# Edge-weight split and the one-hot matmuls that build the adjacency windows, moved from float32 to float32r pairs

A Trainium2 kernel in raw Bass, reviewed for correctness before it was run.

## The reference

~~~python
import numpy as np
import jax
import jax.numpy as jnp
def _softmax(x, axis=-1):
    return jax.nn.softmax(x, axis=axis)
def _gelu(x):
    return jax.nn.gelu(x, approximate=True)
def _silu(x):
    return jax.nn.silu(x)
def _sigmoid(x):
    return jax.nn.sigmoid(x)
def _layernorm(x, axis=-1, eps=1e-05):
    m = jnp.mean(x, axis=axis, keepdims=True)
    v = jnp.var(x, axis=axis, keepdims=True)
    return (x - m) / jnp.sqrt(v + eps)
def _scatter_add(tgt, idx, src, axis=0):
    return tgt.at[idx].add(src)
def _segment_sum(src, seg, n):
    return jax.ops.segment_sum(src, seg, n)
kernel_name = 'mk_gps_d1_gnn_r8_17e58e'
def setup_inputs(seed: int=0):
    np.random.seed(seed)
    _w = jnp.asarray
    def _rec_inputs():
        import jax
        import jax.numpy as jnp
        _gk = jax.random.key(seed)
        x = -6.415e-05 + 1 * jax.random.normal(jax.random.fold_in(_gk, 1), (1250, 512), jnp.float32)
        _s = jax.random.randint(jax.random.fold_in(_gk, 2), (10000,), 0, 1250, jnp.int32)
        _d = jax.random.randint(jax.random.fold_in(_gk, 3), (10000,), 0, 1250, jnp.int32)
        _loop = jnp.arange(1250, dtype=jnp.int32)
        src = jnp.concatenate([_s, _d, _loop])
        dst = jnp.concatenate([_d, _s, _loop])
        _o = jnp.argsort(dst, stable=True)
        src = src[_o]
        dst = dst[_o]
        edge_weight = -0.00121341 + 0.998923 * jax.random.normal(jax.random.fold_in(_gk, 12), (21250,), jnp.float32)
        return (x, src, dst, edge_weight)
    x, src, dst, edge_weight = _rec_inputs()
    def _L0_gnn_setup():
        import jax, jax.numpy as jnp
        import numpy as np
        N = 2500
        E = 25000
        D = 512
        H = 512
        def _layernorm(x, gamma, beta, eps=1e-05):
            mu = jnp.mean(x, axis=-1, keepdims=True)
            var = jnp.mean((x - mu) ** 2, axis=-1, keepdims=True)
            return (x - mu) * jax.lax.rsqrt(var + eps) * gamma + beta
        key = jax.random.key(seed)
        ks = jax.random.split(key, 12)
        s = 0.02
        return {'source_features': jax.random.normal(ks[0], (N, D), jnp.float32), 'weighting_gate': jax.random.normal(ks[1], (E,), jnp.float32), 'rel_pair_idx': jax.random.randint(ks[2], (E, 2), 0, N, dtype=jnp.int32), 'Wm': jax.random.normal(ks[3], (D, D // 2), jnp.float32) * s, 'bm': jnp.zeros((D // 2,), jnp.float32), 'W1': jax.random.normal(ks[4], (D, D // 4), jnp.float32) * s, 'b1': jnp.zeros((D // 4,), jnp.float32), 'gamma': jnp.ones((D // 4,), jnp.float32), 'beta': jnp.zeros((D // 4,), jnp.float32), 'W2': jax.random.normal(ks[5], (D // 4, H), jnp.float32) * s, 'b2': jnp.zeros((H,), jnp.float32)}
    _L0_gnn_all = _L0_gnn_setup()
    _L0_gnn_in = {k: v for k, v in _L0_gnn_all.items() if k in ('Wm', 'bm', 'W1', 'b1', 'gamma', 'beta', 'W2', 'b2')}
    del _L0_gnn_all
    def _L0_mix_setup():
        import jax, jax.numpy as jnp
        import numpy as np
        DIM, HEADS, DIM_HEAD = (512, 8, 64)
        key = jax.random.key(seed)
        ks = jax.random.split(key, 9)
        B, T = (4, 512)
        s = 1.0 / np.sqrt(DIM)
        x = jax.random.normal(ks[0], (B, T, DIM), dtype=jnp.float32)
        Wq = jax.random.uniform(ks[1], (DIM, DIM), jnp.float32, -s, s)
        Wk = jax.random.uniform(ks[2], (DIM, DIM), jnp.float32, -s, s)
        Wv = jax.random.uniform(ks[3], (DIM, DIM), jnp.float32, -s, s)
        Wp = jax.random.uniform(ks[4], (DIM, DIM), jnp.float32, -s, s)
        bq = jax.random.uniform(ks[5], (DIM,), jnp.float32, -s, s)
        bk = jax.random.uniform(ks[6], (DIM,), jnp.float32, -s, s)
        bv = jax.random.uniform(ks[7], (DIM,), jnp.float32, -s, s)
        bp = jax.random.uniform(ks[8], (DIM,), jnp.float32, -s, s)
        return {'x': x, 'Wq': Wq, 'bq': bq, 'Wk': Wk, 'bk': bk, 'Wv': Wv, 'bv': bv, 'Wp': Wp, 'bp': bp}
    _L0_mix_all = _L0_mix_setup()
    _L0_mix_in = {k: v for k, v in _L0_mix_all.items() if k in ('Wq', 'bq', 'Wk', 'bk', 'Wv', 'bv', 'Wp', 'bp')}
    del _L0_mix_all
    def _L0_ffn_setup():
        import jax, jax.numpy as jnp
        import numpy as np
        B, S, D, F, E = (4, 256, 512, 256, 8)
        key = jax.random.key(seed)
        k = jax.random.split(key, 5)
        x = jax.random.normal(k[0], (B, S, D), dtype=jnp.float32)
        Ws = jax.random.normal(k[1], (D, E), dtype=jnp.float32) * 0.02
        bs = jnp.zeros((E,), dtype=jnp.float32)
        W1 = jax.random.normal(k[2], (E, D, F), dtype=jnp.float32) * 0.02
        b1 = jnp.zeros((E, F), dtype=jnp.float32)
        W2 = jax.random.normal(k[3], (E, F, D), dtype=jnp.float32) * 0.02
        b2 = jnp.zeros((E, D), dtype=jnp.float32)
        return {'x': x, 'Ws': Ws, 'bs': bs, 'W1': W1, 'b1': b1, 'W2': W2, 'b2': b2}
    _L0_ffn_all = _L0_ffn_setup()
    _L0_ffn_in = {k: v for k, v in _L0_ffn_all.items() if k in ('Ws', 'bs', 'W1', 'b1', 'W2', 'b2')}
    del _L0_ffn_all
    return {'x': x, 'src': src, 'dst': dst, 'edge_weight': edge_weight, 'L0_gnn_Wm': _L0_gnn_in['Wm'], 'L0_gnn_bm': _L0_gnn_in['bm'], 'L0_gnn_W1': _L0_gnn_in['W1'], 'L0_gnn_b1': _L0_gnn_in['b1'], 'L0_gnn_gamma': _L0_gnn_in['gamma'], 'L0_gnn_beta': _L0_gnn_in['beta'], 'L0_gnn_W2': _L0_gnn_in['W2'], 'L0_gnn_b2': _L0_gnn_in['b2'], 'L0_mix_Wq': _L0_mix_in['Wq'], 'L0_mix_bq': _L0_mix_in['bq'], 'L0_mix_Wk': _L0_mix_in['Wk'], 'L0_mix_bk': _L0_mix_in['bk'], 'L0_mix_Wv': _L0_mix_in['Wv'], 'L0_mix_bv': _L0_mix_in['bv'], 'L0_mix_Wp': _L0_mix_in['Wp'], 'L0_mix_bp': _L0_mix_in['bp'], 'L0_ffn_Ws': _L0_ffn_in['Ws'], 'L0_ffn_bs': _L0_ffn_in['bs'], 'L0_ffn_W1': _L0_ffn_in['W1'], 'L0_ffn_b1': _L0_ffn_in['b1'], 'L0_ffn_W2': _L0_ffn_in['W2'], 'L0_ffn_b2': _L0_ffn_in['b2']}
def reference(x, src, dst, edge_weight, L0_gnn_Wm, L0_gnn_bm, L0_gnn_W1, L0_gnn_b1, L0_gnn_gamma, L0_gnn_beta, L0_gnn_W2, L0_gnn_b2, L0_mix_Wq, L0_mix_bq, L0_mix_Wk, L0_mix_bk, L0_mix_Wv, L0_mix_bv, L0_mix_Wp, L0_mix_bp, L0_ffn_Ws, L0_ffn_bs, L0_ffn_W1, L0_ffn_b1, L0_ffn_W2, L0_ffn_b2):
    import jax
    import jax.numpy as jnp
    def _L0_gnn_ref(source_features, weighting_gate, rel_pair_idx, Wm, bm, W1, b1, gamma, beta, W2, b2):
        import jax, jax.numpy as jnp
        import numpy as np
        N = 2500
        E = 25000
        D = 512
        H = 512
        def _layernorm(x, gamma, beta, eps=1e-05):
            mu = jnp.mean(x, axis=-1, keepdims=True)
            var = jnp.mean((x - mu) ** 2, axis=-1, keepdims=True)
            return (x - mu) * jax.lax.rsqrt(var + eps) * gamma + beta
        src = rel_pair_idx[:, 0]
        dst = rel_pair_idx[:, 1]
        n_nodes = source_features.shape[0]
        m = jnp.maximum(jnp.max(weighting_gate), jnp.float32(0.0))
        exp_e = jnp.exp(weighting_gate - m)
        row_sum = jax.ops.segment_sum(exp_e, src, num_segments=n_nodes)
        atten_e = exp_e / (row_sum[src] + 1e-06)
        Mfeat = source_features @ Wm + bm
        out0 = jax.ops.segment_sum(atten_e[:, None] * Mfeat[dst], src, num_segments=n_nodes)
        out1 = jax.ops.segment_sum(atten_e[:, None] * Mfeat[src], dst, num_segments=n_nodes)
        message_feats = jnp.concatenate([out0, out1], axis=-1)
        h = message_feats @ W1 + b1
        h = jax.nn.relu(_layernorm(h, gamma, beta))
        h = jax.nn.relu(h @ W2 + b2)
        valid = (row_sum > 0)[:, None]
        return jnp.where(valid, h, jnp.float32(0.0))
    def _L0_mix_ref(x, Wq, bq, Wk, bk, Wv, bv, Wp, bp):
        import jax, jax.numpy as jnp
        import numpy as np
        DIM, HEADS, DIM_HEAD = (512, 8, 64)
        B, T, _ = x.shape
        H, D = (HEADS, DIM_HEAD)
        def proj(W, b):
            return (x @ W.T + b).reshape(B, T, H, D).transpose(0, 2, 1, 3)
        q = jax.nn.softmax(proj(Wq, bq), axis=-1)
        k = jax.nn.softmax(proj(Wk, bk), axis=-1)
        v = proj(Wv, bv)
        k_sum = k.sum(axis=2, keepdims=True)
        D_inv = 1.0 / (q * k_sum).sum(axis=-1, keepdims=True)
        context = jnp.einsum('bhtd,bhte->bhde', k, v)
        out = jnp.einsum('bhtd,bhde->bhte', q, context) * D_inv + q
        out = out.transpose(0, 2, 1, 3).reshape(B, T, H * D)
        return out @ Wp.T + bp
    def _L0_ffn_ref(x, Ws, bs, W1, b1, W2, b2):
        import jax, jax.numpy as jnp
        import numpy as np
        B, S, D, F, E = (4, 256, 512, 256, 8)
        Bb, Ss, Dd = x.shape
        xt = x.reshape(-1, Dd)
        logits = xt @ Ws + bs
        probs = jax.nn.softmax(logits, axis=-1)
        prob_max = jnp.max(probs, axis=-1)
        routes = jnp.argmax(probs, axis=-1)
        onehot = jax.nn.one_hot(routes, W1.shape[0], dtype=xt.dtype)
        def expert_ffn(w1, bb1, w2, bb2):
            h = jax.nn.gelu(xt @ w1 + bb1, approximate=False)
            return h @ w2 + bb2
        y = jax.vmap(expert_ffn)(W1, b1, W2, b2)
        out = jnp.einsum('te,etd->td', onehot, y)
        out = out * prob_max[:, None]
        return out.reshape(Bb, Ss, Dd)
    edge_index_t = jnp.stack([src, dst], axis=1)
    xn = _layernorm(x, axis=-1)
    x = x + _L0_gnn_ref(xn, edge_weight, edge_index_t, L0_gnn_Wm, L0_gnn_bm, L0_gnn_W1, L0_gnn_b1, L0_gnn_gamma, L0_gnn_beta, L0_gnn_W2, L0_gnn_b2) + _L0_mix_ref(xn[None], L0_mix_Wq, L0_mix_bq, L0_mix_Wk, L0_mix_bk, L0_mix_Wv, L0_mix_bv, L0_mix_Wp, L0_mix_bp)[0]
    x = x + _L0_ffn_ref(_layernorm(x, axis=-1)[None], L0_ffn_Ws, L0_ffn_bs, L0_ffn_W1, L0_ffn_b1, L0_ffn_W2, L0_ffn_b2)[0]
    return x
_drawn_inputs = setup_inputs
def setup_inputs(seed=0):
    import zlib
    import numpy as np
    out = dict(_drawn_inputs(seed))
    spreads = {'L0_gnn_bm': (0.0, 0.1),
     'L0_gnn_b1': (0.0, 0.1),
     'L0_gnn_gamma': (1.0, 0.6),
     'L0_gnn_beta': (0.0, 0.689),
     'L0_gnn_b2': (0.0, 0.1),
     'L0_ffn_bs': (0.0, 0.596),
     'L0_ffn_b1': (0.0, 0.8),
     'L0_ffn_b2': (0.0, 0.349)}
    factors = {'L0_mix_Wq': 4.397,
     'L0_mix_bq': 8.0,
     'L0_mix_Wk': 8.0,
     'L0_mix_bk': 8.0,
     'L0_mix_Wv': 6.047,
     'L0_mix_bv': 3.788,
     'L0_ffn_W1': 3.132,
     'L0_ffn_W2': 2.941}
    for name, (base, spread) in spreads.items():
        noise = np.random.default_rng([zlib.crc32(name.encode()), seed]).standard_normal(out[name].shape)
        drawn = base * np.exp(spread * noise) if base else spread * noise
        out[name] = jnp.asarray(drawn.astype(out[name].dtype))
    for name, factor in factors.items():
        out[name] = (out[name] * factor).astype(out[name].dtype)
    return out
~~~

## The kernel before

This version passed the check below.

Parts that the change does not touch are left out, as marked.

~~~python
from contextlib import ExitStack
import numpy as np
import concourse.bass as bass
import concourse.mybir as mybir
F32 = mybir.dt.float32
I32 = mybir.dt.int32
F16 = mybir.dt.float16
F32R = mybir.dt.float32r
ALU = mybir.AluOpType
ACT = mybir.ActivationFunctionType
X = mybir.AxisListType.X
N, D, NE = 1250, 512, 21250
TP, NT = 125, 10
KD = D // 128
H, DH = 8, 64
MD, GH = D // 2, D // 4
E, F = 8, 256
KF = F // 128
EC = NE // TP
CH = 128
NC = (N + E * (CH - 1)) // CH
RING = 8
PADID = 2000
W_ROW = D + 4
R_P, R_RS, R_NM = D, D + 1, D + 2
LN_EPS = 1e-5
WIN = 250
NW = N // WIN
AW = WIN + 1
NB = NT * NW
GC = 10
NG = EC // GC
NCH = (NE + NB * (CH - 1)) // CH
SLOTS = NCH * CH
RW = 4
DIV = 1049
BATCH = 16
RB = 6
WB0, WBANKS, IDLE_IN, IDLE_OUT = 2, 4, 6, 7
TRASH, SPARE = NB * AW, 4
HALF = 112
RUN_UP = 12
CONSTS, CW = {}, 0
for _n, _w in (("ident", 128), ("ones", 128), ("cols", WIN), ("buck", NB), ("chunks", 2), ("trash", 1),
               ("tag", NT), ("prefer", NT * E), ("chunk", NC * E), ("eps", 1)):
    CONSTS[_n] = (CW, _w)
    CW += _w
HALVES, HW = {}, 0
for _n, _w in (("ones", TP), ("before", TP), ("strip", 2 * (NG + 1)), ("upto", NG)):
    HALVES[_n] = (HW, _w)
    HW += _w
BIAS, BW = {}, 0
# ... lines 53 to 56 left out
SMALL, SW = {}, 0
# ... lines 58 to 60 left out
FOLD, FW = {}, 0
# ... lines 62 to 64 left out
REGION = 41184
WN = 3 * D
WP = WN + MD
LOTS = [(2 * i, min(2 * i + 2, NG)) for i in range((NG + 1) // 2)]
def build(nc, x, edge_src, edge_dst, edge_w, consts, halves, biases, small, fold, wqkv, wp, bvt, w1f, w2f, b2f, out):
    with ExitStack() as ctx:
        def sb(name, shape, dt=F32):
            return ctx.enter_context(nc.sbuf_tensor(name, shape, dt))
        def sem(name):
            return ctx.enter_context(nc.semaphore(name))
        slots = nc.dram_tensor("slots", [SLOTS, RW], F32).ap()
        x1_rows = nc.dram_tensor("x1_rows", [N, W_ROW], F32).ap()
# ... lines 77 to 83 left out
        xn = sb("xn", [TP, 2, D])
        def const(name):
            a, w = CONSTS[name]
            return cst[:, a:a + w]
        def half(name):
            a, w = HALVES[name]
            return hlf[:, a:a + w]
        def bias(name):
            a, w = BIAS[name]
            return bia[0:TP, a:a + w]
# ... lines 94 to 104 left out
        q_sb = place("q_sb", 20480, [TP, NT, D])
        k_sb = place("k_sb", 25600, [TP, 2, D])
        v_sb = place("v_sb", 26624, [TP, 2, KD, 129])
        xT_hi = place("xT_hi", 27656, [128, 2, KD, TP], F32R)
        xT_lo = place("xT_lo", 28656, [128, 2, KD, TP], F32R)
        msg = place("msg", 29656, [TP, NT, MD])
        fld = place("fld", 29656, [128, FW])
        wp_raw = place("wp_raw", 32216, [128, KD, D])
        wp_hi = place("wp_hi", 34264, [128, KD, D], F32R)
        wp_lo = place("wp_lo", 36312, [128, KD, D], F32R)
        qT = place("qT", 0, [128, KD, N])
        ao = k_sb
        E0 = 34264
        hot = place("hot", E0, [TP, EC, NB], F16)
        record = place("record", E0 + 4256, [TP, EC, RW])
        src_i = place("src_i", E0 + 4936, [TP, EC], I32)
        dst_i = place("dst_i", E0 + 5112, [TP, EC], I32)
        wraw = place("wraw", E0 + 5288, [TP, EC])
        s_hi = place("s_hi", E0 + 5464, [TP, EC], I32)
        d_hi = place("d_hi", E0 + 5640, [TP, EC], I32)
        bucket = place("bucket", E0 + 5816, [TP, EC])
        slot_i = place("slot_i", E0 + 5992, [TP, EC], I32)
        row_i = place("row_i", E0 + 6168, [TP, EC], I32)
        picked = place("picked", E0 + 6344, [TP, GC, NB])
        of_b = place("of_b", E0 + 6344, [TP, 4, 2, NB])
        zeros = place("zeros", E0 + 6344, [128, 172])
        adj = place("adj", 0, [TP, (NB + SPARE) * AW])
        adjw = adj[:, 0:NB * AW].rearrange("p (t w n) -> p t w n", t=NT, w=NW)
        adjT = place("adjT", 13560, [TP, NT, N])
        got = place("got", 32216, [128, NCH, RW])
        s_hot = place("s_hot", 33272, [128, RB, 126])
        d_hot = place("d_hot", 34032, [128, RB, 252])
        hidc = place("hidc", 26064, [128, 2, WIN])
        hid = place("hid", 26568, [TP, 2, 2, GH])
        hidT = place("hidT", 27080, [128, 2, WIN])
        upd = place("upd", 27584, [TP, 2, D])
        x2T = place("x2T", 28608, [128, 2, KD, TP])
        w1_sb = [place("w1a", 36568, [128, KD // 2, E * F]), place("w1b", 20480, [128, KD // 2, E * F])]
        w2_hi = place("w2_hi", 0, [128, KF, E * D], F32R)
        w2_raw = place("w2_raw", 8192, [128, KF, E * D])
        w2_lo = place("w2_lo", 8192, [128, KF, E * D], F32R)
        b2_sb = place("b2_sb", 16384, [128, E * D])
        row_hot = place("row_hot", 25136, [TP, NT, CH], F16)
        chunk_tag = place("chunk_tag", 25776, [TP, NT, NC], F16)
        rec_c = rec_all[:, 0:RING * W_ROW].rearrange("p (r n) -> p r n", r=RING)
        h_sb = place("h_sb", 25864, [128, 2, F])
        hT = place("hT", 26376, [128, 2, KF, CH])
# ... lines 152 to 198 left out
        banks = ctx.enter_context(nc.psum_tensor("banks", [128, 8, 512], F32))
# ... lines 200 to 216 left out
            return a[:, i // 2, i % 2 * half:(i % 2 + 1) * half]
        w1g = fld[:, FOLD["w1g"][0]:FOLD["w1g"][0] + KD * GH].rearrange("p (a k n) -> p a k n", a=2, k=2)
        wmt = fld[:, 0:2 * D].rearrange("p (k n) -> p k n", k=2)
        bm_col = fld[:, FOLD["bm"][0]:FOLD["bm"][0] + 2]
        ld_const, ld_half, ld_edge, ld_w, ld_bias, ld_small, ld_fold = (
            sem("ld_const"), sem("ld_half"), sem("ld_edge"), sem("ld_w"), sem("ld_bias"), sem("ld_small"),
            sem("ld_fold"))
        ld_x = [sem("ld_x0"), sem("ld_x1")]
        ld_wp, ld_w1, ld_b2, ld_bias2 = sem("ld_wp"), sem("ld_w1"), sem("ld_b2"), sem("ld_bias2")
        ld_wk = [sem(f"ld_wk{k}") for k in range(KD)]
        ld_w2k = [sem(f"ld_w2k{i}") for i in range(4)]
        ld_rec = [sem(f"ld_rec{r}") for r in range(RING)]
        ld_got = sem("ld_got")
        slot_zero, slot_st, x1_st = sem("slot_zero"), sem("slot_st"), sem("x1_st")
        out_st = [sem("out_st0"), sem("out_st1")]
        zeros_set, top_col, top_row, top_val, top_bc, top_sb, w_exp = (
            sem("zeros_set"), sem("top_col"), sem("top_row"), sem("top_val"), sem("top_bc"), sem("top_sb"), sem("w_exp"))
        hot_ok, count_ps, count_ok, total_ps, first_ok, own_ok, own_ps, at_ok = (
            sem("hot_ok"), sem("count_ps"), sem("count_ok"), sem("total_ps"), sem("first_ok"), sem("own_ok"),
            sem("own_ps"), sem("at_ok"))
        pre_ps, pick_ok, lot_ok = sem("pre_ps"), sem("pick_ok"), sem("lot_ok")
        fold_ps, fold_hi, fold_ok, foldb_ok = sem("fold_ps"), sem("fold_hi"), sem("fold_ok"), sem("foldb_ok")
        w_hi_ok, w_lo_ok, xT_lo_ok, wp_hi_ok, wp_lo_ok, aoT_lo_ok = (
            sem("w_hi_ok"), sem("w_lo_ok"), sem("xT_lo_ok"), sem("wp_hi_ok"), sem("wp_lo_ok"), sem("aoT_lo_ok"))
        stat_ok, var_ok, std_ok, xn_ok, xT_ps, xT_ok = (
            sem("stat_ok"), sem("var_ok"), sem("std_ok"), sem("xn_ok"), sem("xT_ps"), sem("xT_ok"))
        q_ps, k_ps, v_ps, m_ps = sem("q_ps"), sem("k_ps"), sem("v_ps"), sem("m_ps")
        q_got, k_got, v_ok, m_ok = sem("q_got"), sem("k_got"), sem("v_ok"), sem("m_ok")
        shifted, exp_ok, soft_ok, qT_ps, qT_ok, ctx_ps, ctx_ok, ctx_ok1, ctxd_zero = (
            sem("shifted"), sem("exp_ok"), sem("soft_ok"), sem("qT_ps"), sem("qT_ok"), sem("ctx_ps"), sem("ctx_ok"),
            sem("ctx_ok1"), sem("ctxd_zero"))
        row_ps, row_ok, bp_ok = sem("row_ps"), sem("row_ok"), sem("bp_ok")
# ... lines 249 to 280 left out
        def _(sp):
# ... lines 282 to 287 left out
            sp.dma_start(hlf[:, :], halves).then_inc(ld_half, 16)
            sp.wait_ge(zeros_set, 1)
            slots_v = slots.rearrange("(p a n) k -> p a (n k)", p=128, a=5)
            sp.dma_start(slots_v, zeros[:, :].unsqueeze(1).to_broadcast([128, 5, 172])).then_inc(slot_zero, 16)
            xv = x.rearrange("(t p) d -> p t d", p=TP)
            for h in range(2):
# ... lines 294 to 303 left out
            sp.wait_ge(mix_ps, NT)
            sp.wait_ge(slot_st, 16 * EC)
            sp.dma_start(got[:, :, :], slots.rearrange("(p c) k -> p c k", p=128)).then_inc(ld_got, 16)
            sp.dma_start(w1_sb[0][:, :, :], w1f[:, 0:KD // 2, :]).then_inc(ld_w1, 16)
            sp.wait_ge(hid_ps, NW)
            for i in range(4):
                sp.dma_start(piece(w2_raw, i), piece(w2f, i)).then_inc(ld_w2k[i], 16)
            sp.dma_start(w1_sb[1][:, :, :], w1f[:, KD // 2:KD, :]).then_inc(ld_w1, 16)
            sp.dma_start(b2_sb[:, :], b2f.partition_broadcast(128)).then_inc(ld_b2, 16)
            for t in range(NT):
                sp.wait_ge(x1_ok, t + 1)
                split(sp, lambda a, b: x1_rows[t * TP + a:t * TP + b, 0:D], lambda a, b: rec[a:b, t, :], x1_st)
            sp.wait_ge(fac_ok, 1)
            sp.dma_start(x1_rows.rearrange("(t p) n -> p t n", p=TP)[:, :, D:W_ROW],
                         factors[:, :, :]).then_inc(fac_st, 16)
        @block.gpsimd
        def _(pool):
            pool.memset(zeros[:, :], 0.0).then_inc(zeros_set, 1)
            pool.wait_ge(slot_zero, 16)
            pool.wait_ge(w_exp, 1)
            for g in range(NG):
                if g == 0 or lot_of[g] != lot_of[g - 1]:
                    pool.wait_ge(lot_ok, lot_of[g] + 1)
                for c in range(g * GC, (g + 1) * GC):
                    pool.indirect_dma_start(slots, bass.IndirectOffsetOnAxis(ap=row_i[:, c:c + 1], axis=0),
                                            record[:, c, :], None).then_inc(slot_st, 16)
            pool.wait_ge(bp_ok, NT)
            for t in range(NT):
                pool.wait_ge(relu_ok, t + 1)
                pool.tensor_tensor(rec[:, t, :], rec[:, t, :], upd[:, t % 2, :], ALU.add).then_inc(x1_ok, 1)
            pool.wait_ge(w2_hi_ok, 1)
            pool.tensor_tensor(piece(w2_lo, 0), piece(w2_raw, 0), piece(w2_hi, 0), ALU.subtract).then_inc(w2_lo_ok0, 1)
            pool.wait_ge(x1_st, 32 * NT)
            pool.wait_ge(fac_st, 16)
            pool.wait_ge(id_ok, 1)
            def gather(c):
                if c >= RING:
                    pool.wait_ge(o_ok, c - RING + 1)
                pool.indirect_dma_start(rec_c[:, c % RING, :], None, x1_rows,
                                        bass.IndirectOffsetOnAxis(ap=get_i[:, c:c + 1], axis=0)
# ... lines 344 to 346 left out
            for c in range(NC):
                pool.wait_ge(o_ok, c + 1)
                pool.indirect_dma_start(out, bass.IndirectOffsetOnAxis(ap=out_i[:, c:c + 1], axis=0),
                                        o_sb[:, c % 2, :], None, bounds_check=N - 1,
                                        oob_is_err=False).then_inc(out_st[c % 2], 16)
                if c + RING < NC:
                    gather(c + RING)
            pool.wait_ge(out_st[0], 16 * ((NC + 1) // 2))
            pool.wait_ge(out_st[1], 16 * (NC // 2))
        @block.tensor
        def _(pe):
            pe.wait_ge(ld_const, 16)
            pe.wait_ge(ld_half, 16)
            pe.wait_ge(top_col, 1)
            pe.transpose(bank[3][0:1, 0:TP], top[:, 0:1], ident[0:TP, 0:TP]).then_inc(top_row, 1)
            for g in range(NG):
                pe.wait_ge(hot_ok, g // 4 + 1 if g < 16 else 4)
# ... lines 364 to 367 left out
            mm.then_inc(count_ps, 1)
            pe.wait_ge(top_val, 1)
            pe.matmul(bank[4][0:TP, 0:1], ones[0:1, 0:TP], top[0:1, 2:3], start=True, stop=True).then_inc(top_bc, 1)
            pe.wait_ge(count_ok, 1)
            pe.matmul(bank[3][0:TP, 256:256 + NB], half("ones")[0:NG + 1, :], counts[:, :],
                      start=True, stop=True).then_inc(total_ps, 1)
            def prefix(g):
                if g >= 2:
# ... lines 376 to 384 left out
                pe.matmul(p3, half("upto")[0:NG + 1, g:g + 1].to_broadcast([NG + 1, TP]),
                          counts[:, :].unsqueeze(1).to_broadcast([NG + 1, GC, NB]), start=False, stop=True,
                          skip_group_check=True).then_inc(pre_ps, 1)
            prefix(0)
            prefix(1)
# ... lines 390 to 395 left out
            mm.then_inc(fold_ps, 1)
            pe.wait_ge(top_sb, 1)
            for k in range(2):
                mm = pe.matmul(bank[4][0:TP, 0:MD].rearrange("p (a n) -> p a n", a=2),
# ... lines 400 to 521 left out
            pe.wait_ge(mix_ok, NT)
            pe.wait_ge(slot_st, 16 * EC)
            for _ in range(RUN_UP):
                pe.matmul(bank[0][:, 0:WIN], ident, const("cols"), start=True, stop=True)
            at = [pe.alloc_register(f"pe_at{i}") for i in range(2 * BATCH)]
            for c in range(NCH):
                i = c % BATCH
                if i == 0:
                    h, o = c // HALF, c % HALF
                    n = min(BATCH, NCH - c)
                    pe.load(at[0:n], at_i[h:h + 1, o:o + n])
                    pe.load(at[BATCH:BATCH + n], at_i[2 + h:3 + h, o:o + n])
                b_in = pe.snap(at[i], min_val=WB0, max_val=WB0 + WBANKS - 1)
                b_new = pe.snap(at[BATCH + i], min_val=WB0, max_val=IDLE_IN)
                if c >= WBANKS:
                    pe.wait_ge(win_ok, c - WBANKS + 1)
                pe.matmul(banks[0:TP, bass.ds(b_new, 1), AW + 1:AW + 2], ones_row, zero_col, start=True, stop=False,
                          skip_group_check=True)
                pe.wait_ge(chunk_ok, c + 1)
                pe.matmul(banks[0:TP, bass.ds(b_in, 1), 0:AW], s_hot[:, c % RB, 0:TP], d_hot[:, c % RB, 0:AW],
                          start=False, stop=True, skip_group_check=True).then_inc(chunk_ps, 1)
            def adj_turn(t, part_):
                n = 3 * t + part_
                lo, hi = (0, 4, 8)[part_], (4, 8, 10)[part_]
                if n >= 3:
                    m = n - 3
                    pe.wait_ge(turn_a if m % 2 == 0 else turn_v, m // 2 + 1)
                for j in range(lo, hi):
                    mm = pe.transpose(turn_at(n)[0:TP, (j - lo) * TP:(j - lo + 1) * TP],
                                      adjw[:, t, j // 2, j % 2 * TP:(j % 2 + 1) * TP], ident[0:TP, 0:TP])
                mm.then_inc(turn_ps, 1)
            def inward(t):
                for w in range(NW):
                    pe.matmul(hid_at(w), msg[:, t, GH:MD], adjw[:, t, w, 0:WIN], start=(t == 0),
                              stop=False, skip_group_check=True)
            pe.wait_ge(mix_ok, NT)
# ... lines 558 to 584 left out
            def hid_out(t):
# ... lines 586 to 588 left out
                pe.matmul(upd_at(t), hidT[:, t // 2 % 2, t % 2 * TP:(t % 2 + 1) * TP], little("w2g"),
                          start=True, stop=True).then_inc(upd_ps, 1)
            def x2_turn(t):
                pe.wait_ge(x2_ok, t + 1)
# ... lines 593 to 687 left out
        def _(dve):
            steps = [0]
            def own_step(ins):
                ins.then_inc(v_step, 1)
                steps[0] += 1
                dve.wait_ge(v_step, steps[0])
            dve.wait_ge(ld_edge, 64)
            dve.tensor_scalar(s_hi[:, :], src_i[:, :], float(DIV), None, ALU.mult)
            own_step(dve.tensor_scalar(d_hi[:, :], dst_i[:, :], float(DIV), None, ALU.mult))
            dve.tensor_scalar(s_hi[:, :], s_hi[:, :], 17, None, ALU.logical_shift_right)
            own_step(dve.tensor_scalar(d_hi[:, :], d_hi[:, :], 18, None, ALU.logical_shift_right))
            dve.scalar_tensor_tensor(bucket[:, :], s_hi[:, :], float(NW), d_hi[:, :], ALU.mult, ALU.add)
            dve.scalar_tensor_tensor(record[:, :, 0], s_hi[:, :], -float(TP), src_i[:, :], ALU.mult, ALU.add)
            dve.scalar_tensor_tensor(record[:, :, 1], d_hi[:, :], -float(WIN), dst_i[:, :], ALU.mult, ALU.add)
            dve.wait_ge(ld_w, 32)
            own_step(dve.tensor_reduce(top[:, 0:1], wraw[:, :], X, ALU.max))
            dve.engine_nop().then_inc(top_col, 1)
            dve.memset(record[:, :, 3], 0.0)
            dve.wait_ge(ld_const, 16)
            for i in range(4):
                a, b = 4 * GC * i, (4 * GC * (i + 1) if i < 3 else EC)
                dve.tensor_tensor(hot[:, a:b, :], const("buck")[0:TP, :].unsqueeze(1).to_broadcast([TP, b - a, NB]),
                                  bucket[:, a:b].unsqueeze(2).to_broadcast([TP, b - a, NB]),
                                  ALU.is_equal).then_inc(hot_ok, 1)
                if i == 0:
                    dve.wait_ge(top_row, 1)
                    own_step(dve.tensor_reduce(top[0:1, 1:2], bank[3][0:1, 0:TP], X, ALU.max))
                    dve.tensor_scalar(top[0:1, 2:3], top[0:1, 1:2], 0.0, -1.0, ALU.max, ALU.mult).then_inc(top_val, 1)
            dve.wait_ge(count_ps, 1)
            with nc.allow_low_precision(reason="whole numbers up to GC * TP, exact in float16"):
                dve.tensor_reduce(counts[:, :], bank[2][0:NG + 1, 0:GC * NB].rearrange("p (c b) -> p b c", c=GC), X,
                                  ALU.add).then_inc(count_ok, 1)
            dve.memset(prs[:, 2, :], 0.0)
            dve.wait_ge(top_bc, 1)
            dve.tensor_copy(top[:, 3:4], bank[4][0:TP, 0:1]).then_inc(top_sb, 1)
            dve.wait_ge(total_ps, 1)
            own_step(dve.tensor_scalar(pr_i[:, 0, :], bank[3][0:TP, 256:256 + NB], float(CH - 1), None, ALU.add))
# ... lines 725 to 728 left out
            own_step(dve.tensor_tensor(prs[0:1, 2, :], prs[0:1, 1, :], prs[0:1, 0, :], ALU.subtract))
            dve.tensor_scalar(counts[0:1, :], prs[0:1, 2, :], float(CH), None, ALU.mult).then_inc(first_ok, 1)
            def pick(g):
                dve.wait_ge(pre_ps, g + 1)
# ... lines 733 to 784 left out
            dve.wait_ge(fold_ps, 2)
            dve.tensor_copy(bias("m"), bank[4][0:TP, 0:MD]).then_inc(foldb_ok, 1)
            dve.wait_ge(own_ps, 1)
            dve.tensor_copy(at_i[:, 0:TP], bank[3][0:8, 0:TP]).then_inc(at_ok, 1)
            for k in range(KD):
                dve.wait_ge(w_hi_ok, k + 1)
                dve.tensor_tensor(w_lo[:, k, 0:WN], w_raw[:, k, :], w_hi[:, k, 0:WN], ALU.subtract).then_inc(w_lo_ok, 1)
            for i in range(2):
                dve.wait_ge(fold_hi, i + 1)
                dve.tensor_tensor(w_lo[:, 2 * i:2 * i + 2, WN:WP], bank[(5, 7)[i]][:, :].rearrange("p (k n) -> p k n", k=2),
                                  w_hi[:, 2 * i:2 * i + 2, WN:WP], ALU.subtract).then_inc(fold_ok, 1)
            dve.wait_ge(std_ok, 1)
            own_step(dve.reciprocal(rstd[:, :], std[:, :]))
            def norm(t):
                if t >= 2:
                    dve.wait_ge(xT_ps, t - 1)
                dve.tensor_scalar(xn[:, t % 2, :], rec[:, t, 0:D], mv[:, t, 0:1], rstd[:, t:t + 1],
                                  ALU.subtract, ALU.mult).then_inc(xn_ok, 1)
            def xT_split(t):
                dve.wait_ge(xT_ok, t + 1)
                dve.tensor_tensor(xT_lo[:, t % 2, :, :], bank[0][:, 0:KD * TP].rearrange("p (k n) -> p k n", k=KD),
                                  xT_hi[:, t % 2, :, :], ALU.subtract).then_inc(xT_lo_ok, 1)
            norm(0)
            norm(1)
# ... lines 809 to 813 left out
            for t in range(NT):
# ... lines 815 to 818 left out
                def shift(i, b, a, ps, got_):
                    dve.wait_ge(ps, t + 1)
                    dve.tensor_tensor(a, bank[3 + i][0:TP, :], bias(b), ALU.add).then_inc(got_, 1)
                    dve.wait_ge(got_, t + 1)
                    own_step(dve.tensor_reduce(hmax[:, i, :], heads[i], X, ALU.max))
                    dve.tensor_tensor(heads[i], heads[i], hmax[:, i, :].unsqueeze(2).to_broadcast([TP, H, DH]),
                                      ALU.subtract).then_inc(shifted, 1)
                g = 2 * t + 2
                if g < NG:
# ... lines 828 to 838 left out
                dve.wait_ge(m_ps, t + 1)
                dve.tensor_tensor(msg[:, t, :], bank[6][0:TP, 0:MD], bias("m"), ALU.add).then_inc(m_ok, 1)
                dve.wait_ge(exp_ok, 2 * t + 2)
                own_step(dve.reciprocal(hrec[:, :, :], hsum[:, :, :]))
                for i in range(2):
                    last = dve.tensor_tensor(heads[i], heads[i], hrec[:, i, :].unsqueeze(2).to_broadcast([TP, H, DH]),
                                             ALU.mult)
                last.then_inc(soft_ok, 1)
            dve.wait_ge(wp_hi_ok, 1)
            for k in range(KD):
                dve.tensor_tensor(wp_lo[:, k, :], wp_raw[:, k, :], wp_hi[:, k, :], ALU.subtract).then_inc(wp_lo_ok, 1)
            dve.wait_ge(ctx_ps, NT)
            ctx_copies(dve.tensor_copy, 0).then_inc(ctx_ok, 1)
            def aoT_split(t):
                dve.wait_ge(aoT_ok, t + 1)
                dve.tensor_tensor(xT_lo[:, t % 2, :, :], bank[5 + t % 2][:, 0:KD * TP].rearrange("p (k n) -> p k n", k=KD),
                                  xT_hi[:, t % 2, :, :], ALU.subtract).then_inc(aoT_lo_ok, 1)
            def attend(t):
                dve.wait_ge(num_ps, t + 1)
# ... lines 858 to 862 left out
                for hf in range(2):
                    last = dve.tensor_tensor(
                        ao[:, t % 2, hf * 256:(hf + 1) * 256].rearrange("p (k h d) -> p k h d", k=2, h=2),
                        num_at(t, hf)[:, :, 0:128].rearrange("p k (h d) -> p k h d", h=2),
                        rden[:, hf, :, :].unsqueeze(3).to_broadcast([TP, 2, 2, DH]), ALU.mult)
                last.then_inc(num_used, 1)
                dve.wait_ge(num_used, t + 1)
                dve.tensor_tensor(ao[:, t % 2, :], ao[:, t % 2, :], q_sb[:, t, :], ALU.add).then_inc(ao_ok, 1)
# ... lines 871 to 873 left out
            for t in range(NT):
                attend(t)
                if t == 0:
                    dve.wait_ge(row_ps, 1)
                    dve.wait_ge(ld_bias2, 16)
                    dve.tensor_tensor(bias("p"), bias("p"), bank[6][0:TP, :], ALU.add).then_inc(row_ok, 1)
                if t >= 1:
                    aoT_split(t - 1)
                if t >= 2:
                    mix_add(t - 2)
            aoT_split(NT - 1)
            dve.wait_ge(num_ps, NT)
            dve.wait_ge(m_ps, NT)
            dve.memset(adj[:, :], 0.0).then_inc(adj_zero, 1)
            mix_add(NT - 2)
            mix_add(NT - 1)
            dve.memset(d_hot[:, :, WIN:AW], 1.0)
            for t in range(NT):
                dve.wait_ge(mix_ok, t + 1)
                dve.tensor_tensor(rec[:, t, :], rec[:, t, :], bias("p"), ALU.add).then_inc(bp_ok, 1)
            dve.wait_ge(ld_got, 16)
            for c in range(NCH):
                if c >= RB:
                    dve.wait_ge(chunk_ps, c - RB + 1)
                dve.tensor_scalar(d_hot[:, c % RB, 0:WIN], const("cols"), got[:, c, 1:2], None, ALU.is_equal)
                dve.tensor_scalar(s_hot[:, c % RB, 0:TP], const("cols")[:, 0:TP], got[:, c, 0:1], got[:, c, 2:3],
                                  ALU.is_equal, ALU.mult).then_inc(chunk_ok, 1)
            dve.wait_ge(win_ok, NCH)
            own_step(dve.tensor_reduce(rs[:, :], adjw[:, :, :, WIN], X, ALU.add))
            dve.tensor_scalar(valid[:, :], rs[:, :], 0.0, None, ALU.is_gt)
            own_step(dve.tensor_scalar(rse[:, :], rs[:, :], 1e-6, None, ALU.add))
            own_step(dve.reciprocal(rinv[:, :], rse[:, :]))
            dve.engine_nop().then_inc(rinv_ok, 1)
            def turn_copy(n):
                t, part_ = n // 3, n % 3
                lo, hi = (0, 4, 8)[part_], (4, 8, 10)[part_]
                dve.wait_ge(turn_ps, n + 1)
                dve.tensor_copy(adjT[:, lo:hi, t * TP:(t + 1) * TP],
                                turn_at(n)[0:TP, 0:(hi - lo) * TP].rearrange("p (j n) -> p j n", j=hi - lo)
                                ).then_inc(turn_v, 1)
            def scale_adj(t):
                a = adjw[:, t, :, 0:WIN]
                dve.tensor_scalar(a, a, rinv[:, t:t + 1], None, ALU.mult).then_inc(odd_ok, 1)
            scale_adj(1)
            for t in range(NT):
# ... lines 919 to 923 left out
            def hid_var(w):
# ... lines 925 to 928 left out
                for i in range(2):
                    last = dve.bn_aggr(mv[:, 2 * w + i, :], stat[:, 2 * w + i, :])
                last.then_inc(hvar_ok, 1)
            def hid_norm(w):
                dve.wait_ge(hstd_ok, w + 1)
# ... lines 934 to 936 left out
                for i in range(2):
                    t = 2 * w + i
                    last = dve.tensor_scalar(hid[:, w % 2, i, :], bank[0][0:TP, i * GH:(i + 1) * GH], mv[:, t, 0:1],
                                             rstd[:, t:t + 1], ALU.subtract, ALU.mult)
                last.then_inc(hn_ok, 1)
            def upd_bias(t):
                dve.wait_ge(upd_ps, t + 1)
                if t >= 2:
                    dve.wait_ge(x1_ok, t - 1)
                dve.tensor_tensor(upd[:, t % 2, :], upd_at(t), bias("g2"), ALU.add).then_inc(upd_ok, 1)
            def x1_norm(t):
                dve.wait_ge(x1_ok, t + 1)
# ... lines 949 to 951 left out
                if t >= 2:
                    dve.wait_ge(x2T_ps, t - 1)
                dve.tensor_scalar(xn[:, t % 2, :], rec[:, t, :], mv[:, t, 0:1], None, ALU.subtract).then_inc(x2_ok, 1)
            for w in range(1, NW + 3):
                if w < NW + 1:
# ... lines 957 to 984 left out
            own_step(dve.tensor_reduce(best[:, :], eq[:, :, :], X, ALU.max))
            dve.tensor_tensor(oh16[:, :, :], prefer, over_e(best[:, :]), ALU.is_equal).then_inc(oh_ok, 1)
            dve.tensor_tensor(oh[:, :, :], prefer, over_e(best[:, :]), ALU.is_equal)
            dve.wait_ge(lexp_ok, 1)
# ... lines 989 to 1010 left out
            dve.tensor_tensor(chunk_tag[:, :, :], chunk_hot[:, :, :],
                              const("tag")[0:TP, :].unsqueeze(2).to_broadcast([TP, NT, NC]), ALU.mult).then_inc(tab_ok, 1)
            own_step(dve.tensor_tensor(own[:, :, :], cnt[0:1, 1:2, :].to_broadcast([1, NC, E]),
                                       const("chunk")[0:1, :].rearrange("p (c e) -> p c e", c=NC), ALU.is_le))
# ... lines 1015 to 1025 left out
            def finish(c):
# ... lines 1027 to 1033 left out
                dve.scalar_tensor_tensor(o_sb[:, c % 2, :], y_sb[:, c % 2, :],
                                         rec_c[:, c % RING, R_P:R_P + 1], rec_c[:, c % RING, 0:D], ALU.mult, ALU.add).then_inc(o_ok, 1)
            def hT_split(c):
                dve.wait_ge(hT_hi_ok, c + 1)
                dve.tensor_tensor(hT_lo[:, c % 2, :, :], hT[:, c % 2, :, :], hT_hi[:, c % 2, :, :],
                                  ALU.subtract).then_inc(hT_lo_ok, 1)
            for i in range(1, 4):
                dve.wait_ge(w2_hi_ok, i + 1)
                dve.tensor_tensor(piece(w2_lo, i), piece(w2_raw, i), piece(w2_hi, i),
                                  ALU.subtract).then_inc(w2_lo_ok, 1)
            dve.wait_ge(exp_of, 1)
            dve.wait_ge(ld_b2, 16)
            h_copy(0)
            for c in range(NC):
                hT_split(c)
                if c + 1 < NC:
                    h_copy(c + 1)
                dve.wait_ge(ld_rec[c % RING], 16 * (c // RING + 1))
                finish(c)
        @block.scalar
        def _(act):
            act.wait_ge(ld_w, 32)
            act.wait_ge(top_sb, 1)
            act.activation(record[:, :, 2], wraw[:, :], ACT.Exp, bias=top[:, 3:4]).then_inc(w_exp, 1)
            for k in range(KD):
                act.wait_ge(ld_wk[k], 16)
                act.activation(w_hi[:, k, 0:WN], w_raw[:, k, :], ACT.Copy).then_inc(w_hi_ok, 1)
            act.wait_ge(fold_ps, 1)
            for i in range(2):
                act.activation(w_hi[:, 2 * i:2 * i + 2, WN:WP], bank[(5, 7)[i]][:, :].rearrange("p (k n) -> p k n", k=2),
                               ACT.Copy).then_inc(fold_hi, 1)
            act.wait_ge(var_ok, NT)
            act.activation(std[:, :], mv[:, :, 1], ACT.Sqrt, bias=const("eps")[0:TP, :]).then_inc(std_ok, 1)
            def x_copy(t):
                act.wait_ge(xT_ps, t + 1)
                if t >= 2:
                    act.wait_ge(m_ps, t - 1)
                act.activation(xT_hi[:, t % 2, :, :],
                               bank[0][:, 0:KD * TP].rearrange("p (k n) -> p k n", k=KD), ACT.Copy).then_inc(xT_ok, 1)
            def q_copy(t):
                act.wait_ge(qT_ps, t + 1)
                if t == 0:
                    act.wait_ge(w_lo_ok, KD)
                act.activation(qT[:, :, t * TP:(t + 1) * TP],
                               bank[0][:, 0:KD * TP].rearrange("p (k n) -> p k n", k=KD), ACT.Copy).then_inc(qT_ok, 1)
            x_copy(0)
            for t in range(NT):
                if t + 1 < NT:
                    x_copy(t + 1)
                for i, a in enumerate((q_sb[:, t, :], k_sb[:, t % 2, :])):
                    act.wait_ge(shifted, 2 * t + i + 1)
                    for h in range(H):
                        ah = a[:, h * DH:(h + 1) * DH]
                        last = act.activation(ah, ah, ACT.Exp, accum_out=hsum[:, i, h:h + 1])
                    last.then_inc(exp_ok, 1)
                if t == NT - 2:
                    act.wait_ge(ld_wp, 32)
                    act.wait_ge(pick_ok, NG)
                    act.activation(wp_hi[:, :, :], wp_raw[:, :, :], ACT.Copy).then_inc(wp_hi_ok, 1)
                act.wait_ge(v_ps, t + 1)
                if t >= 2:
                    act.wait_ge(ctx_ps, t - 1)
                act.activation(v_sb[:, t % 2, :, 0:128], bank[5][0:TP, :].rearrange("p (k n) -> p k n", k=KD),
                               ACT.Copy).then_inc(v_ok, 1)
                if t >= 1:
                    q_copy(t - 1)
            q_copy(NT - 1)
            act.wait_ge(ctx_ps, NT)
            act.wait_ge(ctxd_zero, 1)
            ctx_copies(lambda dst, src: act.activation(dst, src, ACT.Copy), 1).then_inc(ctx_ok1, 1)
            act.wait_ge(m_ps, NT)
            for t in range(NT):
# ... lines 1106 to 1108 left out
                act.activation(xT_hi[:, t % 2, :, :],
                               bank[5 + t % 2][:, 0:KD * TP].rearrange("p (k n) -> p k n", k=KD),
                               ACT.Copy).then_inc(aoT_ok, 1)
            act.wait_ge(at_ok, 1)
            act.wait_ge(adj_zero, 1)
            act.wait_ge(mix_ok, NT)
            at = [act.alloc_register(f"act_at{i}") for i in range(2 * BATCH)]
            for c in range(NCH):
# ... lines 1117 to 1123 left out
                w = act.snap(at[BATCH + i], min_val=0, max_val=TRASH + (SPARE - 1) * AW)
                act.wait_ge(chunk_ps, c + 1)
                if c >= SPARE:
                    act.wait_ge(win_ok, c - SPARE + 1)
                act.activation(adj[:, bass.ds(w, AW)].unsqueeze(1), banks[0:TP, bass.ds(b_out, 1), 0:AW], ACT.Copy
                               ).then_inc(win_ok, 1)
            def scale_adj(t):
                a = adjw[:, t, :, 0:WIN]
                act.activation(a, a, ACT.Copy, scale=rinv[:, t:t + 1]).then_inc(even_ok, 1)
            def turn_copy(n):
                t, part_ = n // 3, n % 3
                lo, hi = (0, 4, 8)[part_], (4, 8, 10)[part_]
                act.wait_ge(turn_ps, n + 1)
                act.activation(adjT[:, lo:hi, t * TP:(t + 1) * TP],
                               turn_at(n)[0:TP, 0:(hi - lo) * TP].rearrange("p (j n) -> p j n", j=hi - lo),
                               ACT.Copy).then_inc(turn_a, 1)
            act.wait_ge(rinv_ok, 1)
            scale_adj(0)
# ... lines 1142 to 1230 left out
def constants():
# ... lines 1232 to 1243 left out
    put("prefer", np.tile(E - np.arange(E), NT)[None, :])
# ... lines 1245 to 1258 left out
def kernel(x, src, dst, edge_weight, L0_gnn_Wm, L0_gnn_bm, L0_gnn_W1, L0_gnn_b1, L0_gnn_gamma, L0_gnn_beta,
# ... lines 1260 to 1285 left out
    args = {k: nc.dram_tensor(f"in_{k}", v.shape, mybir.dt.from_np(v.dtype), kind="ExternalInput").ap()
            for k, v in arrays.items()}
    out = nc.dram_tensor("out", (N, D), F32, kind="ExternalOutput").ap()
# ... lines 1289 to 1292 left out
~~~

## The change

The adjacency build multiplies a weighted source one-hot by a destination one-hot, 215 chunks in all, with float32 matmuls. This version carries each exponentiated edge weight as a float32r high part and a float32r remainder, stored in fields 2 and 3 of the edge record. Each chunk then runs two float32r matmuls (`WT = 2`) that accumulate into the same PSUM window. The destination one-hot gains a zero column, so the moving operand is an even 252 columns wide.

~~~diff
--- before.py
+++ after.py
@@ -32,8 +32,9 @@
 NG = EC // GC
 NCH = (NE + NB * (CH - 1)) // CH
 SLOTS = NCH * CH
 RW = 4
+WT = 2
 DIV = 1049
 BATCH = 16
 RB = 6
 WB0, WBANKS, IDLE_IN, IDLE_OUT = 2, 4, 6, 7
@@ -116,8 +117,9 @@
         ao = k_sb
         E0 = 34264
         hot = place("hot", E0, [TP, EC, NB], F16)
         record = place("record", E0 + 4256, [TP, EC, RW])
+        record_r = place("record_r", E0 + 4256, [TP, EC, RW], F32R)
         src_i = place("src_i", E0 + 4936, [TP, EC], I32)
         dst_i = place("dst_i", E0 + 5112, [TP, EC], I32)
         wraw = place("wraw", E0 + 5288, [TP, EC])
         s_hi = place("s_hi", E0 + 5464, [TP, EC], I32)
@@ -131,10 +133,10 @@
         adj = place("adj", 0, [TP, (NB + SPARE) * AW])
         adjw = adj[:, 0:NB * AW].rearrange("p (t w n) -> p t w n", t=NT, w=NW)
         adjT = place("adjT", 13560, [TP, NT, N])
         got = place("got", 32216, [128, NCH, RW])
-        s_hot = place("s_hot", 33272, [128, RB, 126])
-        d_hot = place("d_hot", 34032, [128, RB, 252])
+        s_hot = place("s_hot", 33088, [128, RB, WT, 126], F32R)
+        d_hot = place("d_hot", 34608, [128, RB, 252], F32R)
         hidc = place("hidc", 26064, [128, 2, WIN])
         hid = place("hid", 26568, [TP, 2, 2, GH])
         hidT = place("hidT", 27080, [128, 2, WIN])
         upd = place("upd", 27584, [TP, 2, D])
@@ -228,10 +230,11 @@
         ld_rec = [sem(f"ld_rec{r}") for r in range(RING)]
         ld_got = sem("ld_got")
         slot_zero, slot_st, x1_st = sem("slot_zero"), sem("slot_st"), sem("x1_st")
         out_st = [sem("out_st0"), sem("out_st1")]
-        zeros_set, top_col, top_row, top_val, top_bc, top_sb, w_exp = (
-            sem("zeros_set"), sem("top_col"), sem("top_row"), sem("top_val"), sem("top_bc"), sem("top_sb"), sem("w_exp"))
+        zeros_set, top_col, top_row, top_val, top_bc, top_sb, w_exp, w_high, w_rest = (
+            sem("zeros_set"), sem("top_col"), sem("top_row"), sem("top_val"), sem("top_bc"), sem("top_sb"), sem("w_exp"),
+            sem("w_high"), sem("w_rest"))
         hot_ok, count_ps, count_ok, total_ps, first_ok, own_ok, own_ps, at_ok = (
             sem("hot_ok"), sem("count_ps"), sem("count_ok"), sem("total_ps"), sem("first_ok"), sem("own_ok"),
             sem("own_ps"), sem("at_ok"))
         pre_ps, pick_ok, lot_ok = sem("pre_ps"), sem("pick_ok"), sem("lot_ok")
@@ -318,10 +321,12 @@
                          factors[:, :, :]).then_inc(fac_st, 16)
         @block.gpsimd
         def _(pool):
             pool.memset(zeros[:, :], 0.0).then_inc(zeros_set, 1)
+            pool.wait_ge(w_high, 1)
+            pool.tensor_tensor(record_r[:, :, 3], wraw[:, :], record_r[:, :, 2], ALU.subtract).then_inc(w_rest, 1)
             pool.wait_ge(slot_zero, 16)
-            pool.wait_ge(w_exp, 1)
+            pool.wait_ge(w_rest, 1)
             for g in range(NG):
                 if g == 0 or lot_of[g] != lot_of[g - 1]:
                     pool.wait_ge(lot_ok, lot_of[g] + 1)
                 for c in range(g * GC, (g + 1) * GC):
@@ -537,10 +542,12 @@
                     pe.wait_ge(win_ok, c - WBANKS + 1)
                 pe.matmul(banks[0:TP, bass.ds(b_new, 1), AW + 1:AW + 2], ones_row, zero_col, start=True, stop=False,
                           skip_group_check=True)
                 pe.wait_ge(chunk_ok, c + 1)
-                pe.matmul(banks[0:TP, bass.ds(b_in, 1), 0:AW], s_hot[:, c % RB, 0:TP], d_hot[:, c % RB, 0:AW],
-                          start=False, stop=True, skip_group_check=True).then_inc(chunk_ps, 1)
+                for i in range(WT):
+                    mm = pe.matmul(banks[0:TP, bass.ds(b_in, 1), 0:AW + 1], s_hot[:, c % RB, i, 0:TP],
+                                   d_hot[:, c % RB, 0:AW + 1], start=False, stop=(i == WT - 1), skip_group_check=True)
+                mm.then_inc(chunk_ps, 1)
             def adj_turn(t, part_):
                 n = 3 * t + part_
                 lo, hi = (0, 4, 8)[part_], (4, 8, 10)[part_]
                 if n >= 3:
@@ -701,9 +708,8 @@
             dve.scalar_tensor_tensor(record[:, :, 1], d_hi[:, :], -float(WIN), dst_i[:, :], ALU.mult, ALU.add)
             dve.wait_ge(ld_w, 32)
             own_step(dve.tensor_reduce(top[:, 0:1], wraw[:, :], X, ALU.max))
             dve.engine_nop().then_inc(top_col, 1)
-            dve.memset(record[:, :, 3], 0.0)
             dve.wait_ge(ld_const, 16)
             for i in range(4):
                 a, b = 4 * GC * i, (4 * GC * (i + 1) if i < 3 else EC)
                 dve.tensor_tensor(hot[:, a:b, :], const("buck")[0:TP, :].unsqueeze(1).to_broadcast([TP, b - a, NB]),
@@ -886,19 +892,22 @@
             dve.wait_ge(m_ps, NT)
             dve.memset(adj[:, :], 0.0).then_inc(adj_zero, 1)
             mix_add(NT - 2)
             mix_add(NT - 1)
-            dve.memset(d_hot[:, :, WIN:AW], 1.0)
+            dve.tensor_copy(d_hot[:, :, WIN:AW], ones[:, 0:RB].unsqueeze(2))
+            dve.tensor_scalar(d_hot[:, :, AW:AW + 1], ones[:, 0:RB].unsqueeze(2), 0.0, None, ALU.mult)
             for t in range(NT):
                 dve.wait_ge(mix_ok, t + 1)
                 dve.tensor_tensor(rec[:, t, :], rec[:, t, :], bias("p"), ALU.add).then_inc(bp_ok, 1)
             dve.wait_ge(ld_got, 16)
             for c in range(NCH):
                 if c >= RB:
                     dve.wait_ge(chunk_ps, c - RB + 1)
                 dve.tensor_scalar(d_hot[:, c % RB, 0:WIN], const("cols"), got[:, c, 1:2], None, ALU.is_equal)
-                dve.tensor_scalar(s_hot[:, c % RB, 0:TP], const("cols")[:, 0:TP], got[:, c, 0:1], got[:, c, 2:3],
-                                  ALU.is_equal, ALU.mult).then_inc(chunk_ok, 1)
+                for i in range(WT):
+                    last = dve.tensor_scalar(s_hot[:, c % RB, i, 0:TP], const("cols")[:, 0:TP], got[:, c, 0:1],
+                                             got[:, c, 2 + i:3 + i], ALU.is_equal, ALU.mult)
+                last.then_inc(chunk_ok, 1)
             dve.wait_ge(win_ok, NCH)
             own_step(dve.tensor_reduce(rs[:, :], adjw[:, :, :, WIN], X, ALU.add))
             dve.tensor_scalar(valid[:, :], rs[:, :], 0.0, None, ALU.is_gt)
             own_step(dve.tensor_scalar(rse[:, :], rs[:, :], 1e-6, None, ALU.add))
@@ -1053,9 +1062,11 @@
         @block.scalar
         def _(act):
             act.wait_ge(ld_w, 32)
             act.wait_ge(top_sb, 1)
-            act.activation(record[:, :, 2], wraw[:, :], ACT.Exp, bias=top[:, 3:4]).then_inc(w_exp, 1)
+            act.activation(wraw[:, :], wraw[:, :], ACT.Exp, bias=top[:, 3:4]).then_inc(w_exp, 1)
+            act.wait_ge(w_exp, 1)
+            act.activation(record_r[:, :, 2], wraw[:, :], ACT.Copy).then_inc(w_high, 1)
             for k in range(KD):
                 act.wait_ge(ld_wk[k], 16)
                 act.activation(w_hi[:, k, 0:WN], w_raw[:, k, :], ACT.Copy).then_inc(w_hi_ok, 1)
             act.wait_ge(fold_ps, 1)
~~~

## The check

The check is the build for the chip, then a run in the instruction-level simulator with its race detector on. The run must end, and the outputs must be finite and agree with the reference within bounds. The ways it can end:

A. it passes
B. a data race: two accesses to the same memory (SBUF, PSUM or DRAM) that nothing orders, a PSUM bank conflict among them
C. a semaphore race: a wait that different increments can meet, or an increment or clear that is not ordered with a wait and can change what the wait sees
D. deadlock or hang: instructions wait on each other for ever, whether the build finds the cycle, the simulator stops, or the run times out
E. NaN or inf turns up in an output or on the way
F. wrong values: finite, but they differ from the reference by more than the check allows
G. a read of memory that was never written or still holds another tile's data, or an access out of bounds
H. the build refuses the kernel: no space, an operand or instruction that the hardware rules do not allow, or a check of the builder such as low-precision accumulation
I. the chip stops the program with an error

## The review, before the run

**Space.** `NCH` is (21250 + 50·127)//128 = 215.
- `got` covers words 32216 to 33076.
- `s_hot` starts at 33088 and takes 6·2·126 = 1512, ending at 34600.
- `d_hot` starts at 34608 and ends at 36120. `w1a` begins at 36568, so none of these overlap.

The owners just before are `wp_raw` and `wp_hi` (34264 to 36312). The `d_hot` setup follows `mix_add(NT - 1)`, where the old memset into `wp_hi` words also stood. `s_hot` is written after `ld_got`, which SP issues only after `mix_ps` reaches NT. The 576 extra words at the end of `d_hot` still lie inside `wp_hi`. Some placements are not shown, but during this phase SP loads only `got` and `w1a`. Later writers follow `win_ok` or `hid_ps`.

**Weight chain.**
- `wraw` is now overwritten in place by Exp. Its earlier reader, the DVE max, is ordered before that through `top_col`, `top_row`, `top_val`, `top_bc` and `top_sb`.
- ACT waits on its own `w_exp` before copying into `record_r[:, :, 2]`.
- Pool waits on `w_high` before it reads `wraw` and field 2, then waits on its own `w_rest` before any scatter reads `record[:, c, :]`.
- DVE wrote fields 0 and 1 before `top_col`, and `lot_ok` still gates each lot.
- The removed memset of field 3 is replaced by Pool's full write of all 170 columns.
- Unused slots remain zero from `slot_zero`, so both weight parts are zero there.
- Nothing on the path to `w_high` needs Pool beyond `zeros_set`, which comes first. Waiting there before `slot_zero` therefore forms no cycle.

**Chunk ring.** DVE issues three writes per chunk, and the last increments `chunk_ok` once. PE issues two matmuls, and the second increments `chunk_ps` once. Both counts stay at one per chunk, so `chunk_ps, c - RB + 1`, `win_ok, c - WBANKS + 1` and ACT's `chunk_ps, c + 1` keep their meaning. PE completes matmuls in order, so the second one's increment covers the first one's reads. The inner `i` shadows the batch index only after `b_in` and `b_new` are taken, and the next trip sets it again.

**PSUM.** The opening `start=True` matmul writes column 252 and clears the bank's bits. The data matmuls now write columns 0 to 251, so they do not touch column 252. With bits clear, the first data matmul overwrites and the second adds, and later chunks of the bucket add. Under the zero-region rule in the Trainium skill's PSUM page, neither `start=False` matmul disturbs the other. ACT still copies only 251 columns.

**Initialisation.** Column 250 gets ones and column 251 gets `ones` times 0.0. Columns 0 to 249 are written each trip. `s_hot[..., 0:TP]` is fully written for both `i` before `chunk_ok`. That `ones` is filled on all 128 partitions is inferred from its width and use; its definition is not shown.

**Operand rules.** Both matmul operands are float32r, written by compute instructions that output that dtype. A 125-column float32r stationary matches the tile width of `xT_hi`. The moving width is even, and row starts sit at even words. Pool subtraction with a float32r input and output already exists for `w2_lo`. The `record`/`record_r` alias adds no unordered access.

**Numerics.** The remainder is formed from the rounded high part, so the pair keeps about float32 precision. Rounding again into `s_hot` changes nothing, the one-hots are exact, and sums stay in float32. The row-sum column receives the same two terms. A router tie could flip on last-bit differences, but the risk is small.

**Least trusted place:** the 252-column float32r matmul with a register-selected output bank. The dtype and the dynamic bank meet there for the first time in the code shown.

Chances: A 87%, B 2%, C 1%, D 1%, E 1%, F 3%, G 2%, H 3%, I 0%.

Forecast: A.

## The result

The version read memory that it had not written, or went out of bounds.

~~~text
RuntimeError: Attempt to read data for sbuf tensor record_64 (id: 28) accessed memory that's potentially conflicting with
  - record_r_65 (line 102, 
~~~

## The repair

A later version passed the same check. Against the failing version:

~~~diff
--- before.py
+++ after.py
@@ -112,19 +112,18 @@
         fld = place("fld", 29656, [128, FW])
         wp_raw = place("wp_raw", 32216, [128, KD, D])
         wp_hi = place("wp_hi", 34264, [128, KD, D], F32R)
         wp_lo = place("wp_lo", 36312, [128, KD, D], F32R)
         qT = place("qT", 0, [128, KD, N])
         ao = k_sb
         E0 = 34264
         hot = place("hot", E0, [TP, EC, NB], F16)
         record = place("record", E0 + 4256, [TP, EC, RW])
-        record_r = place("record_r", E0 + 4256, [TP, EC, RW], F32R)
         src_i = place("src_i", E0 + 4936, [TP, EC], I32)
         dst_i = place("dst_i", E0 + 5112, [TP, EC], I32)
         wraw = place("wraw", E0 + 5288, [TP, EC])
         s_hi = place("s_hi", E0 + 5464, [TP, EC], I32)
         d_hi = place("d_hi", E0 + 5640, [TP, EC], I32)
         bucket = place("bucket", E0 + 5816, [TP, EC])
         slot_i = place("slot_i", E0 + 5992, [TP, EC], I32)
         row_i = place("row_i", E0 + 6168, [TP, EC], I32)
         picked = place("picked", E0 + 6344, [TP, GC, NB])
@@ -170,18 +169,19 @@
         factors = sb("factors", [TP, NT, 4])
         hmax = sb("hmax", [TP, 2, H])
         hsum = sb("hsum", [TP, 2, H])
         hrec = sb("hrec", [TP, 2, H])
         ctxd = sb("ctxd", [128, 4, 130])
         rden = sb("rden", [TP, 2, 2, 2])
         counts = sb("counts", [NG + 1, NB], F16)
         pr_i = sb("pr_i", [TP, 2, NB], I32)
         prs = sb("prs", [TP, 3, NB])
+        w_part = sb("w_part", [TP, EC], F32R)
         some = sb("some", [TP, NB])
         of_c = sb("of_c", [TP, 5, 2])
         bank_i = sb("bank_i", [TP, 2, 2], I32)
         at_i = sb("at_i", [8, 128], I32)
         rs = sb("rs", [TP, NT])
         rse = sb("rse", [TP, NT])
         rinv = sb("rinv", [TP, NT])
         valid = sb("valid", [TP, NT])
         oh16 = sb("oh16", [TP, NT, E], F16)
@@ -317,21 +317,22 @@
                 sp.wait_ge(x1_ok, t + 1)
                 split(sp, lambda a, b: x1_rows[t * TP + a:t * TP + b, 0:D], lambda a, b: rec[a:b, t, :], x1_st)
             sp.wait_ge(fac_ok, 1)
             sp.dma_start(x1_rows.rearrange("(t p) n -> p t n", p=TP)[:, :, D:W_ROW],
                          factors[:, :, :]).then_inc(fac_st, 16)
         @block.gpsimd
         def _(pool):
             pool.memset(zeros[:, :], 0.0).then_inc(zeros_set, 1)
             pool.wait_ge(w_high, 1)
-            pool.tensor_tensor(record_r[:, :, 3], wraw[:, :], record_r[:, :, 2], ALU.subtract).then_inc(w_rest, 1)
+            pool.tensor_copy(record[:, :, 2], w_part[:, :]).then_inc(w_rest, 1)
+            pool.tensor_tensor(record[:, :, 3], wraw[:, :], w_part[:, :], ALU.subtract).then_inc(w_rest, 1)
             pool.wait_ge(slot_zero, 16)
-            pool.wait_ge(w_rest, 1)
+            pool.wait_ge(w_rest, 2)
             for g in range(NG):
                 if g == 0 or lot_of[g] != lot_of[g - 1]:
                     pool.wait_ge(lot_ok, lot_of[g] + 1)
                 for c in range(g * GC, (g + 1) * GC):
                     pool.indirect_dma_start(slots, bass.IndirectOffsetOnAxis(ap=row_i[:, c:c + 1], axis=0),
                                             record[:, c, :], None).then_inc(slot_st, 16)
             pool.wait_ge(bp_ok, NT)
             for t in range(NT):
                 pool.wait_ge(relu_ok, t + 1)
@@ -1059,19 +1060,19 @@
                     h_copy(c + 1)
                 dve.wait_ge(ld_rec[c % RING], 16 * (c // RING + 1))
                 finish(c)
         @block.scalar
         def _(act):
             act.wait_ge(ld_w, 32)
             act.wait_ge(top_sb, 1)
             act.activation(wraw[:, :], wraw[:, :], ACT.Exp, bias=top[:, 3:4]).then_inc(w_exp, 1)
             act.wait_ge(w_exp, 1)
-            act.activation(record_r[:, :, 2], wraw[:, :], ACT.Copy).then_inc(w_high, 1)
+            act.activation(w_part[:, :], wraw[:, :], ACT.Copy).then_inc(w_high, 1)
             for k in range(KD):
                 act.wait_ge(ld_wk[k], 16)
                 act.activation(w_hi[:, k, 0:WN], w_raw[:, k, :], ACT.Copy).then_inc(w_hi_ok, 1)
             act.wait_ge(fold_ps, 1)
             for i in range(2):
                 act.activation(w_hi[:, 2 * i:2 * i + 2, WN:WP], bank[(5, 7)[i]][:, :].rearrange("p (k n) -> p k n", k=2),
                                ACT.Copy).then_inc(fold_hi, 1)
             act.wait_ge(var_ok, NT)
             act.activation(std[:, :], mv[:, :, 1], ACT.Sqrt, bias=const("eps")[0:TP, :]).then_inc(std_ok, 1)
~~~

## Which parts matter

Each of these was run through the same check:

- only the part of the repair at lines 179 to 179 (from `some = sb("some", [TP, NB])`) of the failing version: read memory that it had not written, or went out of bounds, as before
- the repair without its part at lines 121 to 121 (from `record_r = place("record_r", E0 + 4256, [TP, EC, RW], F32R)`) of the failing version: passed the check

## Why

The fault is in the edge record, which this version reaches under two names. `record` is placed at `E0 + 4256` as float32. `record_r = place("record_r", E0 + 4256, [TP, EC, RW], F32R)` is a second tensor over the same bytes.

Different fields are written through different names:
- DVE writes fields 0 and 1 with `record[:, :, 0]` and `record[:, :, 1]`.
- ACT writes field 2 with `act.activation(record_r[:, :, 2], wraw[:, :], ACT.Copy)`.
- Pool writes field 3 with `pool.tensor_tensor(record_r[:, :, 3], wraw[:, :], record_r[:, :, 2], ALU.subtract)`.

Pool then waits for `w_rest`, and the scatter sources `record[:, c, :]`, all four fields, through the first name. The writes come first by semaphore, so time order is not at issue. Fields 2 and 3 now belong to `record_r`, while the read goes through `record`. Here the simulator refuses the read, because its bytes belong to another tensor.

The message fits this: a read "for sbuf tensor record_64" is "potentially conflicting with" `record_r_65`. The scatter is the only read of `record` in the code shown, so it is the natural culprit. The message is cut off and names no instruction.

Sharing bytes is not refused in itself. `w2_raw` and `w2_lo` share offset 8192. There `piece(w2_raw, 0)` is read while its bytes are still its own, and the result is written through `w2_lo`. What the failing version adds is a read through a name that did not write the bytes last.

The repair adds a separate float32r tensor, `w_part = sb("w_part", [TP, EC], F32R)`. ACT now rounds into `w_part`. Pool copies it with `pool.tensor_copy(record[:, :, 2], w_part[:, :])` and subtracts into `record[:, :, 3]`. Every field the scatter reads is then written through `record`.

Both Pool instructions increment `w_rest`, so the wait rises from 1 to 2. That change is bookkeeping for the extra instruction and needed for order, but it does not itself remove the refusal.

The runs of parts decide two points:
- Adding the tensor near `some = sb("some", [TP, NB])` alone fails as before. An unused `w_part` helps nothing.
- The repair with the `record_r` declaration left in place passes. Deleting that line is tidying: here an alias that nothing accesses did no harm.

The cure therefore lies in the redirected ACT and Pool writes together with the tensor they need. Those lines were not run one by one.

The repair really removes the mixed-name access; it does not hide it. It corrects no order or arithmetic visible in the code: the high part and remainder are formed as before, except that field 3 is now stored as float32 and rounded later into `s_hot`. The chunk matmuls, `s_hot`, `d_hot` and the zero column are untouched by the repair and passed with it.

Two things stay open: whether the checker tracks ownership by byte or by wider region, and which scatter was refused.

## On a chip

Probably only the checker objects: both names cover the same offset with the same shape, `w_high` and `w_rest` order the writes before the scatter, and the scatter's source `record` and target `slots` are both declared float32, so its DMA casts nothing; the Trainium skill's DMA page says that even a float32r source is read as float32. This rests on the code and that page; no run on a chip is shown.

## The review in hindsight

The step that went wrong is "The `record`/`record_r` alias adds no unordered access." The sentence is true as far as order goes, but it closed the wrong question. It assumed that a read ordered after a write at the same address is enough, and never asked which tensor's name wrote the bytes last.

The weight-chain paragraph had both names in hand. It listed ACT copying into `record_r[:, :, 2]` and Pool waiting "before any scatter reads `record[:, c, :]`". Putting the writer's name beside the reader's name in that list shows `record_r` against `record`, with no run needed.

The `w2_raw` and `w2_lo` pair would have sharpened it: that overlap passed in the earlier version, and there each read in the code shown goes through the name that holds the bytes. The precedent was cited for dtype ("already exists for `w2_lo`") and not for its access pattern.

G was given 2%. The place named as least trusted, the 252-column float32r matmul with a register-selected bank, was left as it was by the repair and passed.

## What to carry to other kernels

When a change puts a second tensor over existing bytes to obtain another dtype, list for each field the name that wrote it last and the name that reads it. The simulator can refuse a read through the other name even when semaphores order the two and the address, shape and element size agree. An overlap used for reuse, `w2_raw` and `w2_lo`, where the reads shown go through the name that holds the bytes, passed in this kernel. Writing the other dtype into its own tensor and copying into the record's own name also passed.
